# A change to a kernel

A Trainium2 kernel in raw Bass for eight cores. Each change is traced through the code before it is run; then its result is given, and at the end why.

## The inputs

From the reference program:

~~~python
kernel_name = 'mk_decoder_preln_d1_seqx_r2_6950f6'
~~~

The reference program's inputs, by name, type and shape, before any split over the cores:

~~~text
x: float32 [16, 100, 512]
ctx_1024: float32 [16, 722, 512]
L0_attn_qkv_w: float32 [1536, 512]
L0_attn_qkv_b: float32 [1536]
L0_attn_out_w: float32 [512, 512]
L0_attn_out_b: float32 [512]
L0_attn_decay_alpha: float32 [16]
L0_xattn_W_qkv: float32 [512, 1536]
L0_xattn_W_proj: float32 [512, 512]
L0_xattn_b_proj: float32 [512]
L0_ffn_router_w: float32 [16, 512]
L0_ffn_router_b: float32 [16]
L0_ffn_expert_w: float32 [16, 512, 512]
~~~

## The kernel

This version passes the check below. Parts that the changes do not touch are left out, as marked.

~~~python
from contextlib import ExitStack
import concourse.bass as bass
from concourse import mybir
F32 = mybir.dt.float32
F16 = mybir.dt.float16
ALU = mybir.AluOpType
ACT = mybir.ActivationFunctionType
AX = mybir.AxisListType
P = 128
NCORES = 8
B, T, D = 16, 100, 512
LB = B // NCORES
NTK = LB * T
S = 722
H, HD = 16, 32
E = 16
KD = D // P
HB = P // HD
# ... lines 19 to 21 left out
VW = 2 * HD + 1
NU = LB * KD
NSTEP = NU * NC
SROWS = 3 * HD
PADQ = P - T
WS = 64.0
SCALE = float(HD) ** -0.5
# ... lines 29 to 39 left out
PIECES = [("qkv", 0, KD), ("qkv", 1, KD), ("qkv", 2, KD), ("ctx0", 0, KD // 2), ("ctx0", 1, KD // 2), ("xqkv", 1, KD),
          ("xqkv", 2, KD), ("wo", 0, KD), ("xqkv", 0, KD), ("ctx1", 0, KD // 2), ("ctx1", 1, KD // 2), ("wp", 0, KD)]
PIECES += [("expert", e, KD) for e in range(E)]
HALVED = [("qkv", 0), ("qkv", 1), ("qkv", 2), ("xqkv", 1)]
CHUNKS = [(i, kd) for i, (_, _, n) in enumerate(PIECES) for kd in range(n)]
PIECE = {(name, k): i for i, (name, k, _) in enumerate(PIECES)}
def chunks_to(piece):
    return sum(n for _, _, n in PIECES[:piece + 1])
def chunks_of(piece):
    return range(chunks_to(piece) - PIECES[piece][2], chunks_to(piece))
NH = 7
STEPS = [(u, c) for u in range(NU) for c in range(NC)]
STD_AT, NORM_AT, TURN_AT, ROUTE_AT = (5, 2), (5, 3), (5, 4), (6, 0)
def after(step, n):
    return STEPS[STEPS.index(step) + n]
IDLE_AT = {(5, 1): ("T", 0), (5, 2): ("T", 0), (5, 3): ("T", 0), (5, 5): ("R", 0)}
# ... lines 56 to 64 stand in the diff
]
FILL_AT = {}
for _point, _units in (
# ... lines 68 to 74 stand in the diff
    for _k, _unit in enumerate(_units):
        for _part in range(_parts):
            FILL_AT.setdefault(POINTS[_i + _k * _parts + _part], []).append((_unit, _part, _parts))
for _point, _units in (
        ("tail1", [("E", 4)]), ("tail2", [("X", 1)]), ("tail3", [("E", 5)]), ("tail4", [("T", 1), ("E", 6)]),
        ("tail5", [("R", 1)]), ("tail6", [("G", 1), ("I", 1)])):
    FILL_AT[_point] = [(unit, 0, 1) for unit in _units]
EVACUATE_AT = {}
for _point, _units in FILL_AT.items():
    for _unit, _part, _parts in _units:
        if _part == _parts - 1:
            _at = (POINTS + ["tail1"])[POINTS.index(_point) + 1] if _point in POINTS else _point
            EVACUATE_AT.setdefault(_at, []).append(_unit)
FILL = [unit for units in FILL_AT.values() for unit, part, _ in units if part == 0]
# ... lines 89 to 99 stand in the diff
def decoder_layer(nc, x_in, ctx_in, qkv_w, out_w, xqkv_w, xproj_w, router_w, expert_w, qk_bias, row_bias, decay,
                  ident_in, dist_in, ones_in, y_out):
    gate_dram = nc.dram_tensor("gate_scratch", [LB, E, T], F32, kind="Internal").ap()
    with ExitStack() as stack:
        base = -(-nc.sbuf_base // 64) * 64
# ... lines 105 to 115 left out
        def pair(name, shape):
            return at(name + "_hi", shape, F16), at(name + "_lo", shape, F16)
        def ring(name, n, shape, dt):
            return [at(f"{name}{i}", shape, dt) for i in range(n)]
        def sem(name):
            return stack.enter_context(nc.semaphore(name))
# ... lines 122 to 133 left out
        router_raw = at("router_raw", [P, KD, E], F32)
        rT_hi, rT_lo = pair("rT", [P, KD, E])
# ... lines 136 to 142 left out
        att2 = ring("att2", 2, [T, HB, HD], F32)
        av_hi, av_lo = at("av_hi", [T, HB, HD], F32), at("av_lo", [T, HB, HD], F32)
# ... lines 145 to 193 left out
        QS = at("QS", [SROWS + 1, HB, KD, NTK], F16)
# ... lines 195 to 210 left out
        psum = stack.enter_context(nc.psum_tensor("psum", [P, BANKS, 512], F32))
        ident_ld, rows_ld, qkb_ld, dist_ld, router_ld = (
            sem(f"{n}_ld") for n in ("ident", "rows", "qkb", "dist", "router"))
        decay_ld, x_ld = sem("decay_ld"), [sem(f"x_ld{b}") for b in range(LB)]
        half_ld = {PIECE[piece]: sem("half_ld_{}{}".format(*piece)) for piece in HALVED}
        raw_ld = [sem(f"raw_ld{i}") for i in range(NRAW)]
        split_hi, split_lo, split_lo_pool, router_split = (
            sem(n) for n in ("split_hi", "split_lo", "split_lo_pool", "router_split"))
        zeros_set, eps_set, pad_set, ident_set = (sem(f"{n}_set") for n in ("zeros", "eps", "pad", "ident"))
        sp_dve, sp_act, decay_set = sem("sp_dve"), sem("sp_act"), sem("decay_set")
        class Norm:
            def __init__(self, n):
                self.bn, self.var, self.log, self.rec, self.shift, self.xn, self.tr, self.hi, self.lo, self.bias = (
                    sem(f"ln{n}_{s}") for s in ("bn", "var", "log", "rec", "shift", "xn", "tr", "hi", "lo", "bias"))
        ln1, ln2, ln3 = Norm(1), Norm(2), Norm(3)
        ln1_xn1, k_ev, vb_ld = sem("ln1_xn1"), sem("k_ev"), sem("vb_ld")
        qk_mm, qk_ev, v_mm, v_ev = sem("qk_mm"), sem("qk_ev"), sem("v_mm"), sem("v_ev")
        s1_mm, s1_t, s1_max, s1_sub, s1_exp, s1_sum, s1_rec, s1_nrm = (
            sem(f"s1_{n}") for n in ("mm", "t", "max", "sub", "exp", "sum", "rec", "nrm"))
# ... lines 230 to 236 stand in the diff
        nrm, att_rd, at_tr, at_hi, at_lo = sem("nrm"), sem("att_rd"), sem("at_tr"), sem("at_hi"), sem("at_lo")
        lg_set, top_dve, lg_exp, x2e_set = (sem(n) for n in ("lg_set", "top_dve", "lg_exp", "x2e_set"))
        gate_out, gate_ld = sem("gate_out"), [[sem(f"gate_ld{b}_{part}") for part in range(2)] for b in range(LB)]
        half_mm, half_mul, plain_mul = sem("half_mm"), sem("half_mul"), sem("plain_mul")
        e_mm, e_mul, e_add, y_st = sem("e_mm"), sem("e_mul"), sem("e_add"), sem("y_st")
        STACK_DMAS = 3
# ... lines 243 to 271 left out
        def keys_stacked(eng):
            for p in (NU // 2 - 2, NU // 2 - 1):
                eng.wait_ge(ks_ld[p], 16 * STACK_DMAS)
# ... lines 275 to 278 left out
        def split_of(piece):
# ... lines 280 to 282 left out
            if name == "xqkv":
# ... lines 284 to 290 left out
        def split_place_free(eng, piece):
# ... lines 292 to 304 left out
            elif name == "expert":
                last = {1: [("K", KD - 1, 1), ("V", 0, NC - 1)], 2: [("K", NU - 1, 1)], 4: [("V", LB - 1, NC - 1)],
                        5: [("K", NU - 1, 1), ("V", LB - 1, NC - 1)]}[k]
                eng.wait_ge(fill_mm, max(FILL_NO[unit] for unit in last) + 1)
        def first_of_engine(chunk):
            return not any((c in ON_POOL) == (chunk in ON_POOL) for c in chunks_of(CHUNKS[chunk][0]) if c < chunk)
        def weight_scale(piece):
            return 1.0 if PIECES[piece][0].startswith("ctx") else WS
        def split3(hi_a, lo_a, hi_b, lo_b):
            return ((hi_a, hi_b), (hi_a, lo_b), (lo_a, hi_b))
        def bank(i, n=P, cols=512):
# ... lines 316 to 318 left out
        def tokens(b):
            return slice(b * T, b * T + T)
# ... lines 321 to 330 left out
        def _(sp):
            def load(piece):
                if piece >= NRAW:
                    is_split(sp, piece - NRAW)
                name, k, n = PIECES[piece]
                src = {"qkv": qkv_w, "xqkv": xqkv_w, "expert": expert_w, "wo": out_w, "wp": xproj_w,
                       "ctx0": ctx_in[0], "ctx1": ctx_in[1]}[name]
                src = src[k] if name in ("qkv", "xqkv", "expert") else src
                if piece in half_ld:
                    half = slice(0, KD // 2)
                    sp.dma_start(raw_of(piece)[:, half, :], src[:, half, :]).then_inc(half_ld[piece], 16)
                    half = slice(KD // 2, KD)
                    sp.dma_start(raw_of(piece)[:, half, :], src[:, half, :]).then_inc(raw_ld[piece % NRAW], 16)
# ... lines 344 to 346 left out
                sp.dma_start(raw_of(piece), src).then_inc(raw_ld[piece % NRAW], 16)
            for b in range(LB):
                sp.dma_start(X[:, b, :], x_in[:, b, :]).then_inc(x_ld[b], 16)
            sp.dma_start(ident[:], ident_in).then_inc(ident_ld, 16)
            load(0)
            sp.dma_start(decay_row[:], decay).then_inc(decay_ld, 16)
            sp.dma_start(neg_dist[:], dist_in).then_inc(dist_ld, 16)
            load(1)
            sp.dma_start(qkb_col[:], qk_bias).then_inc(qkb_ld, 16)
            load(2)
            sp.dma_start(vb_row, row_bias[:, 0:D]).then_inc(vb_ld, 16)
            for piece in range(3, PIECE["xqkv", 2] + 1):
                load(piece)
            sp.dma_start(rows[:, D:], row_bias[:, D:]).then_inc(rows_ld, 16)
# ... lines 361 to 369 stand in the diff
                    sp.wait_ge(st_mm, (2 * p - 2) * NC)
                two = slice(2 * p % 4, 2 * p % 4 + 2)
                for r, part in enumerate((k_hi, k_hi, k_lo)):
                    sp.dma_start(KS[p % 2][HD * r:HD * r + HD, :, :, :], part[:, two, :]).then_inc(ks_ld[p], 16)
            sp.wait_ge(o1_mm, LB)
            for p in range(2):
                sp.dma_start(KS[p][SROWS:SROWS + 1, :, :, :], ones_in).then_inc(ones_ld, 16)
# ... lines 377 to 384 stand in the diff
                if nxt[0] < len(PIECES):
                    load(nxt[0])
                    nxt[0] += 1
            def send_gates(b):
                filled(sp, ("G", b))
                sp.dma_start(gate_dram[b], gateT[b][:]).then_inc(gate_out, 16)
                sp.wait_ge(gate_out, 16 * (b + 1))
                for part in range(2):
                    es = slice(part * NH, NH if part == 0 else E)
                    sp.dma_start(gateB[:, es, tokens(b)],
                                 gate_dram[b][es, :].partition_broadcast(P)).then_inc(gate_ld[b][part], 16)
# ... lines 396 to 400 left out
            while nxt[0] <= PIECE["expert", NH - 1 + NRAW]:
# ... lines 402 to 405 left out
            for half in range(2):
                sp.wait_ge(e_add, add_no(E - 1) + 1 + half)
                ks = slice(half * KD // 2, (half + 1) * KD // 2)
                sp.dma_start(y_out[:, ks, :], acc[:, ks, :]).then_inc(y_st, 16)
            sp.wait_ge(y_st, 32)
        @block.gpsimd
        def _(pool):
            pool.memset(eps_col[:], LN_EPS).then_inc(eps_set, 1)
            pool.memset(VA[0][:, :, :, HD:HD + 1], 1.0).then_inc(pad_set, 1)
# ... lines 415 to 417 left out
            for j in range(HB):
                pool.tensor_tensor(decay_bias[:, j, :].rearrange("q (f k) -> q f k", f=KD),
                                   neg_dist[:].unsqueeze(1).to_broadcast([T, KD, T]),
                                   rates[:, j, :].unsqueeze(2).to_broadcast([T, KD, T]), ALU.mult).then_inc(decay_set, 1)
# ... lines 422 to 424 left out
            def with_heads(m, column, op):
                b, heads = m // 2, slice(m % 2 * H // 2, (m % 2 + 1) * H // 2)
                pr = probs[b][:].rearrange("q j (f k) -> q (j f) k", f=KD)[:, heads, :]
                return pool.tensor_tensor(pr, pr, column[b][:, heads].unsqueeze(2).to_broadcast([T, H // 2, T]), op)
            def subtract_max(m):
                pool.wait_ge(s1_max, m + 1)
                with_heads(m, sm_max, ALU.add).then_inc(s1_sub, 1)
            def scale_probs(m):
                pool.wait_ge(s1_rec, m + 1)
                with_heads(m, sm_sum, ALU.mult).then_inc(s1_nrm, 1)
            def split(chunk):
                piece, kd = CHUNKS[chunk]
                if chunk not in ON_POOL:
                    return
                if first_of_engine(chunk):
                    split_place_free(pool, piece)
                pool.wait_ge(split_hi, chunk + 1)
                hi, lo = split_of(piece)
                pool.tensor_tensor(lo[:, kd, :], raw_of(piece)[:, kd, :], hi[:, kd, :],
                                   ALU.subtract).then_inc(split_lo_pool, 1)
# ... lines 445 to 452 stand in the diff
            subtract_max(3)
            pool.wait_ge(rows_ld, 16)
            add_bias(ln1, 0, ob_row)
            scale_probs(2)
            add_bias(ln1, 1, ob_row)
            scale_probs(3)
            for k in range(2):
                for chunk in chunks_of(PIECE["ctx1", k]):
                    split(chunk)
            pool.wait_ge(o1_mm, LB)
            pool.memset(VA[1][:, :, :, HD:HD + 1], 1.0).then_inc(pad_set, 1)
# ... lines 464 to 472 left out
            for n in range(NSTEP):
# ... lines 474 to 476 left out
                pool.tensor_tensor(P_lo[r][0:m, 0:HB * T], P32[r][0:m, :], P_hi[r][0:m, 0:HB * T],
                                   ALU.subtract).then_inc(p_los, 1)
                if c == PV_LAG and u > 0:
                    add_parts(u - 1)
                for chunk in SPLIT_AT.get((u, c), []):
                    split(chunk)
# ... lines 483 to 491 left out
            for e in range(NH):
# ... lines 493 to 495 left out
                pool.tensor_tensor(t, t, g, ALU.mult).then_inc(plain_mul, 1)
# ... lines 497 to 503 left out
            for e in FULL[:-1]:
                pool.wait_ge(e_mul, e - NH + 1)
                add_expert(add_no(e), slice(0, NTK))
        @block.scalar
        def _(act):
            def split(chunk):
                piece, kd = CHUNKS[chunk]
                if kd == 0 and piece in half_ld:
                    act.wait_ge(half_ld[piece], 16)
                elif kd == 0 or kd == KD // 2 and piece in half_ld:
                    act.wait_ge(raw_ld[piece % NRAW], 16 * (piece // NRAW + 1))
                if kd == 0:
                    split_place_free(act, piece)
                last = act.activation(split_of(piece)[0][:, kd, :], raw_of(piece)[:, kd, :], ACT.Copy,
                                      scale=weight_scale(piece))
                last.then_inc(split_hi, 1)
            def split_piece(name, k=0):
                for chunk in chunks_of(PIECE[name, k]):
                    split(chunk)
# ... lines 523 to 536 left out
            def split_half(name, k, half):
                for chunk in chunks_of(PIECE[name, k])[half * KD // 2:(half + 1) * KD // 2]:
                    split(chunk)
# ... lines 540 to 543 left out
            split_half("qkv", 0, 0)
            turned_hi(ln1, 1, 3)
            split_half("qkv", 0, 1)
            act.wait_ge(sp_dve, 1)
            act.activation(softplus[:, 1, :], softplus[:, 0, :], ACT.Exp).then_inc(sp_act, 1)
            split_half("qkv", 1, 0)
            act.wait_ge(sp_dve, 2)
            act.activation(softplus[:, 2, :], softplus[:, 1, :], ACT.Ln).then_inc(sp_act, 1)
            split_half("qkv", 1, 1)
            def qk_out(i):
                act.wait_ge(qk_mm, i + 1)
                src = psum[:, 4 + i % 4, 0:NTK]
                turned, done = (qT, qk_ev) if i < KD else (kT, k_ev)
                act.activation(turned[:, i % KD, :], src, ACT.Identity, bias=qkb_col[:, i:i + 1],
                               scale=1.0 / WS).then_inc(done, 1)
            act.wait_ge(qkb_ld, 16)
            qk_out(0)
            qk_out(1)
            split_half("qkv", 2, 0)
# ... lines 563 to 573 stand in the diff
                act.wait_ge(s1_sub, m + 1)
                act.activation(pr, pr, ACT.Exp).then_inc(s1_exp, 1)
            def turned_probs(m):
                b, hf = m // 2, m % 2
                for j2 in range(2):
# ... lines 579 to 584 left out
            def evacuate(point):
                for unit in EVACUATE_AT.get(point, []):
                    i, bk = FILL_NO[unit], fill_bank(unit)
                    if unit[0] not in "KVTE":
                        continue
                    act.wait_ge(fill_mm, i + 1)
                    if unit[0] == "E":
                        e = unit[1]
                        need(act, e_add, e - len(plain) + 1)
                        act.wait_ge(st_mm, (NU - 2) * NC)
                        act.activation(plain[e % len(plain)][:], blocks(bk, width=T), ACT.Copy).then_inc(plain_ev, 1)
                        continue
                    if unit[0] == "K":
                        _, u, hf = unit
                        if u >= 4:
                            act.wait_ge(ks_ld[u // 2 - 2], 16 * STACK_DMAS)
                        act.activation(k_hi[:, u % 4, SH * hf:SH * hf + SH], bank(bk, P, SH), ACT.Copy,
                                       scale=1.0 / WS).then_inc(fill_hi, 1)
                    elif unit[0] == "V":
                        _, b, c = unit
                        if c == 0:
                            act.wait_ge(pad_set, 1 if b == 0 else 2)
                        act.activation(VA[b][0:CS[c], c, :, 0:HD], blocks(bk, CS[c], H, HD), ACT.Copy,
                                       scale=1.0 / WS).then_inc(fill_hi, 1)
# ... lines 609 to 619 stand in the diff
            turned_probs(1)
            exponentials(2)
            evacuate("F5")
            split_piece("wo")
            exponentials(3)
            evacuate("F6")
            attended_hi(0)
            evacuate("F7")
            turned_probs(2)
            split_piece("xqkv", 0)
            evacuate("F8")
            turned_probs(3)
            split_piece("ctx1", 0)
            evacuate("F9")
            split_piece("ctx1", 1)
            attended_hi(1)
            evacuate("F10")
# ... lines 637 to 640 left out
            evacuate("F11")
            for b in range(LB):
                turned_hi(ln2, b, LN2_BANK + b)
            evacuate("F12")
            for f in range(KD):
                act.wait_ge(q_mm, f + 1)
                act.activation(qx_hi[:, f, :], bank(Q_BANKS[f], P, NTK), ACT.Copy, scale=1.0 / WS).then_inc(q_hi, 1)
            evacuate("F13")
            act.wait_ge(ident_ld, 16)
            act.activation(ident16[:], ident[0:T, 0:T], ACT.Copy).then_inc(ident_set, 1)
            def max_out(u):
                b, f = u // KD, u % KD
                act.wait_ge(max_tr, u + 1)
                act.activation(QS[SROWS:SROWS + 1, :, f, tokens(b)],
# ... lines 655 to 663 left out
            for j in range(HB + 1):
                evacuate(f"M{j}")
            max_out(0)
            for n in range(NSTEP):
# ... lines 668 to 675 left out
                evacuate((u, c))
                if c == 5 and u > 0:
                    attended_again_hi(u - 1)
                for chunk in SPLIT_AT.get((u, c), []):
                    split(chunk)
# ... lines 681 to 687 left out
            evacuate("tail1")
            inverse_std(ln3, 1)
            normalised(ln3, 1)
            evacuate("tail3")
            evacuate("tail4")
            gate_exp(1)
            for e in range(NH, E):
                split_piece("expert", e)
        @block.vector
        def _(dve):
            def split(chunk):
                piece, kd = CHUNKS[chunk]
                if chunk in ON_POOL:
                    return
                if first_of_engine(chunk):
                    split_place_free(dve, piece)
                dve.wait_ge(split_hi, chunk + 1)
# ... lines 705 to 710 stand in the diff
            def statistics(st, b):
                dve.bn_stats(stats[:, b, :], X[:, b, :]).then_inc(st.bn, 1)
                dve.wait_ge(st.bn, b + 1)
                dve.bn_aggr(mv[:, b, :], stats[:, b, :]).then_inc(st.var, 1)
            def scale_shift(st, b):
                dve.wait_ge(st.rec, b + 1)
                dve.scalar_tensor_tensor(out=shift[:, b:b + 1], in0=mv[:, b, 0:1], scalar=-1.0, in1=rstd[:, b:b + 1],
                                         op0=ALU.mult, op1=ALU.mult).then_inc(st.shift, 1)
            def turned_lo(st, b, bk):
                dve.wait_ge(st.hi, b + 1)
                dve.scalar_tensor_tensor(out=nT_lo[:, :, tokens(b)], in0=blocks(bk, width=T), scalar=1.0,
                                         in1=nT_hi[:, :, tokens(b)], op0=ALU.mult, op1=ALU.subtract).then_inc(st.lo, 1)
# ... lines 723 to 729 left out
            dve.tensor_scalar(xn[1][:], X[:, 1, :], mv[:, 1, 0:1], rstd[:, 1:2], ALU.subtract, ALU.mult).then_inc(ln1_xn1, 1)
            for b in range(LB):
                turned_lo(ln1, b, 2 + b)
                split(chunks_of(PIECE["qkv", 0])[b])
            dve.wait_ge(decay_ld, 16)
            dve.scalar_tensor_tensor(out=softplus[:, 0, :], in0=decay_row[:], scalar=-1.0, in1=decay_row[:], op0=ALU.mult,
                                     op1=ALU.min).then_inc(sp_dve, 1)
            for kd in range(KD // 2, KD):
                split(chunks_of(PIECE["qkv", 0])[kd])
# ... lines 739 to 744 left out
            split_piece("qkv", 1)
            split_piece("qkv", 2)
            def v_out(b):
                dve.wait_ge(v_mm, b + 1)
                dve.scalar_tensor_tensor(out=V1[b][:], in0=bank(VALUE_BANK + b, T), scalar=1.0 / WS, in1=vb_row, op0=ALU.mult,
                                         op1=ALU.add).then_inc(v_ev, 1)
            def half(hf):
                return slice(hf * H // 2, (hf + 1) * H // 2)
            def by_head(b):
                return probs[b][:].rearrange("q j (f k) -> q (j f) k", f=KD)
            def logits(m):
                b, hf = m // 2, m % 2
                dve.wait_ge(s1_mm, b + 1)
                j, bk = slice(2 * hf, 2 * hf + 2), SCORE_BANK + 2 * hf
                dve.scalar_tensor_tensor(out=probs[b][:, j, :], in0=psum[0:T, bk:bk + 2, 0:KD * T], scalar=SCALE,
                                         in1=decay_bias[:, j, :], op0=ALU.mult, op1=ALU.add).then_inc(s1_t, 1)
            def largest(m):
                b, hf = m // 2, m % 2
                dve.wait_ge(s1_t, m + 1)
                dve.tensor_reduce(sm_max[b][:, half(hf)], by_head(b)[:, half(hf), :], AX.X, ALU.max,
                                  negate=True).then_inc(s1_max, 1)
            def invert_sums(m):
                b, hf = m // 2, m % 2
                dve.wait_ge(s1_exp, m + 1)
                dve.tensor_reduce(sm_sum[b][:, half(hf)], by_head(b)[:, half(hf), :], AX.X, ALU.add).then_inc(s1_sum, 1)
                dve.wait_ge(s1_sum, m + 1)
                dve.reciprocal(sm_sum[b][:, half(hf)], sm_sum[b][:, half(hf)]).then_inc(s1_rec, 1)
            def attended_lo(b):
                dve.wait_ge(o1_hi, b + 1)
                dve.scalar_tensor_tensor(out=attT_lo[:, :, tokens(b)], in0=blocks(ATTEND_BANK + b, width=T), scalar=1.0,
                                         in1=attT_hi[:, :, tokens(b)], op0=ALU.mult, op1=ALU.subtract).then_inc(o1_lo, 1)
            def residual(b, src, bias, done):
                dve.wait_ge(bias, b + 1)
                dve.scalar_tensor_tensor(out=X[:, b, :], in0=src, scalar=1.0 / WS, in1=X[:, b, :], op0=ALU.mult,
                                         op1=ALU.add).then_inc(done, 1)
                dve.wait_ge(done, b + 1)
            def multiply(i, e, src, cols):
# ... lines 782 to 792 left out
                return dve.tensor_tensor(t, src, g, ALU.mult)
            def evacuate(point):
                for unit in EVACUATE_AT.get(point, []):
                    i, bk, kind = FILL_NO[unit], fill_bank(unit), unit[0]
                    if kind == "E":
                        continue
                    if kind in "KVT":
                        dve.wait_ge(fill_hi, TURNED.index(unit) + 1)
                    else:
                        dve.wait_ge(fill_mm, i + 1)
                    if kind == "K":
                        _, u, hf = unit
                        if u >= 4:
                            dve.wait_ge(ks_ld[u // 2 - 2], 16 * STACK_DMAS)
                        cols = slice(SH * hf, SH * hf + SH)
                        last = dve.scalar_tensor_tensor(out=k_lo[:, u % 4, cols], in0=bank(bk, P, SH), scalar=1.0 / WS,
                                                        in1=k_hi[:, u % 4, cols], op0=ALU.mult, op1=ALU.subtract)
                    elif kind == "V":
                        _, b, c = unit
                        va = VA[b][0:CS[c], c, :, :]
                        last = dve.scalar_tensor_tensor(out=va[:, :, HD + 1:VW], in0=blocks(bk, CS[c], H, HD),
                                                        scalar=1.0 / WS, in1=va[:, :, 0:HD], op0=ALU.mult,
                                                        op1=ALU.subtract)
                    elif kind == "T":
                        cols = tokens(unit[1])
                        last = dve.scalar_tensor_tensor(out=nT_lo[:, :, cols], in0=blocks(bk, width=T), scalar=1.0,
                                                        in1=nT_hi[:, :, cols], op0=ALU.mult, op1=ALU.subtract)
                    elif kind == "X":
                        b = unit[1]
                        dve.wait_ge(ln2.bias, b + 1)
                        last = dve.scalar_tensor_tensor(out=X[:, b, :], in0=bank(bk, T), scalar=1.0 / WS,
                                                        in1=X[:, b, :], op0=ALU.mult, op1=ALU.add)
                    elif kind == "R":
                        b = unit[1]
                        dve.wait_ge(rows_ld, 16)
                        last = dve.scalar_tensor_tensor(out=lg[:, b, 0:E], in0=bank(bk, T, E), scalar=1.0 / WS,
                                                        in1=rb_row, op0=ALU.mult, op1=ALU.add)
                    elif kind == "G":
                        last = dve.tensor_copy(gateT[unit[1]][:], bank(bk, E, T))
                    else:
                        keys_stacked(dve)
                        last = dve.tensor_copy(acc[:, :, tokens(unit[1])], blocks(bk, width=T))
                    last.then_inc(fill_free, 1)
                    if kind == "X":
                        filled(dve, unit)
                        statistics(ln3, unit[1])
# ... lines 839 to 857 stand in the diff
            split_piece("xqkv", 2)
            evacuate("F5")
            invert_sums(2)
            evacuate("F6")
            attended_lo(0)
            invert_sums(3)
# ... lines 864 to 874 stand in the diff
            statistics(ln2, 0)
            evacuate("F9")
            attended_lo(1)
            evacuate("F10")
# ... lines 879 to 883 left out
            evacuate("F11")
            for b in range(LB):
                turned_lo(ln2, b, LN2_BANK + b)
            evacuate("F12")
            for f in range(KD):
                dve.wait_ge(q_hi, f + 1)
# ... lines 890 to 895 stand in the diff
                dve.tensor_reduce(negm[:, h:h + 1], psum[0:T, bk:bk + 2, 0:SH], AX.XY, ALU.max,
                                  negate=True).then_inc(max_rd, 1)
            def normalise(u):
                pv = psum[0:T, 6 + u % 2, 0:HB * VW].rearrange("q (j w) -> q j w", w=VW)
                dve.wait_ge(pv_mm, (u + 1) * NC)
                need(dve, att_rd, u)
                dve.reciprocal(rden[:].unsqueeze(2), pv[:, :, HD:HD + 1]).then_inc(nrm, 1)
                dve.wait_ge(nrm, 3 * u + 1)
                scale = rden[:].unsqueeze(2).to_broadcast([T, HB, HD])
                dve.tensor_tensor(av_hi[:], pv[:, :, 0:HD], scale, ALU.mult).then_inc(nrm, 1)
                dve.tensor_tensor(av_lo[:], pv[:, :, HD + 1:VW], scale, ALU.mult).then_inc(nrm, 1)
            def attended_again_lo(u):
                b, f = u // KD, u % KD
                dve.wait_ge(at_hi, u + 1)
                dve.scalar_tensor_tensor(out=attT_lo[:, f, tokens(b)], in0=psum[:, 6 + u % 2, 300:300 + T], scalar=1.0,
                                         in1=attT_hi[:, f, tokens(b)], op0=ALU.mult, op1=ALU.subtract).then_inc(at_lo, 1)
# ... lines 912 to 918 left out
            def largest_logits(b):
# ... lines 920 to 922 left out
                chain(dve.tensor_tensor(ex[:, b, :], lg_b, top8[:, b, 2:3].to_broadcast([T, E]), ALU.subtract))
                chain(dve.match_replace(rep[:, b, :], top8[:, b, :], lg[:, b, :], -BIG))
                chain(dve.tensor_tensor(mask[:, b, :], rep[:, b, 0:E], lg_b, ALU.not_equal))
            def router_softmax(b):
# ... lines 927 to 930 left out
                chain(dve.tensor_tensor(ex_b, ex_b, share(b, 1), ALU.mult))
                chain(dve.tensor_tensor(ex_b, ex_b, mask[:, b, :], ALU.mult))
                chain(dve.tensor_reduce(gsum[:, b, 2:3], ex_b, AX.X, ALU.add))
            def gates(b):
# ... lines 935 to 937 left out
                chain(dve.tensor_tensor(ex_b, ex_b, share(b, 3), ALU.mult))
                chain(dve.tensor_reduce(gsum[:, b, 4:5], ex_b, AX.X, ALU.add))
                chain(dve.tensor_scalar(gsum[:, b, 5:6], gsum[:, b, 4:5], EPS, WS, ALU.max, ALU.mult))
                chain(dve.reciprocal(gsum[:, b, 6:7], gsum[:, b, 5:6]))
                chain(dve.tensor_tensor(gate[:, b, :], ex_b, share(b, 6), ALU.mult))
            def residual_with_router(b):
                dve.tensor_scalar(gsum[:, b, 5:6], gsum[:, b, 4:5], EPS, None, ALU.mult).then_inc(x2e_set, 1)
                dve.wait_ge(x2e_set, 2 * b + 1)
                dve.tensor_scalar(x2e[b][:], X[:, b, :], gsum[:, b, 5:6], None, ALU.add).then_inc(x2e_set, 1)
            for j in range(HB):
                maximum(j)
                evacuate(f"M{j}")
            evacuate("M4")
            for n in range(NSTEP):
                u, c = n // NC, n % NC
                r, m = n % PR, CS[c]
                if c < HB and u + 1 < NU:
                    maximum((u + 1) * HB + c)
                if c == PV_LAG and u > 0:
                    normalise(u - 1)
# ... lines 958 to 964 stand in the diff
                if (u, c) == after(ROUTE_AT, 1):
                    largest_logits(0)
                if (u, c) == after(ROUTE_AT, 2):
                    router_softmax(0)
# ... lines 969 to 974 left out
            evacuate("tail2")
            scale_shift(ln3, 1)
            evacuate("tail4")
            evacuate("tail5")
# ... lines 979 to 982 left out
            evacuate("tail6")
            for e in range(NH, NH + 3):
                split_piece("expert", e)
# ... lines 986 to 988 left out
            for e in range(NH + 3, NH + 6):
                split_piece("expert", e)
            for e in FULL:
                if e + 6 < E:
                    split_piece("expert", e + 6)
                bk = EBANKS[(e - NH) % 4]
                if e < E - 1:
                    dve.wait_ge(e_mm, e - NH + 1)
                    src = psum[:, bk:bk + 2, 0:2 * NTK].rearrange("p k (f t) -> p k f t", f=2)
                    multiply(add_no(e), e, src, slice(0, NTK)).then_inc(e_mul, 1)
            for half in range(2):
                dve.wait_ge(e_mm, len(FULL) + half)
                g = gateB[:, E - 1, :].unsqueeze(1).to_broadcast([P, 2, NTK])
                ks = slice(2 * half, 2 * half + 2)
# ... lines 1003 to 1005 left out
                src = psum[:, EBANKS[(len(FULL) - 1) % 4] + half, 0:2 * NTK].rearrange("p (f t) -> p f t", f=2)
                dve.tensor_tensor(t, src, g, ALU.mult).then_inc(e_mul, 1)
                dve.wait_ge(e_mul, len(FULL) + half)
# ... lines 1009 to 1011 left out
        def _(pe):
            def product(dst, stationary, moving, arrive=None, part=0, parts=1):
                n = 0
                for kd in range(KD):
                    if arrive is not None and n * parts // (3 * KD) == part:
                        arrive(kd)
                    for a, b in split3(*stationary(kd), *moving(kd)):
                        if n * parts // (3 * KD) == part:
# ... lines 1020 to 1029 left out
            def arriving(name, k=0):
                return lambda kd: is_split(pe, PIECE[name, k], kd)
# ... lines 1032 to 1041 left out
            def rows_of(i, part=0, parts=1):
                w, f = i // KD, slice(i % KD * P, i % KD * P + P)
                return product(psum[:, 4 + i % 4, 0:NTK], lambda kd: (wqkv_hi[:, w, kd, f], wqkv_lo[:, w, kd, f]),
                               lambda kd: (nT_hi[:, kd, :], nT_lo[:, kd, :]),
                               arriving("qkv", w) if i % KD == 0 else None, part, parts)
# ... lines 1047 to 1057 left out
            def scores(b):
                for f in range(KD):
                    for j in range(HB):
                        r = slice(HD * j, HD * j + HD)
# ... lines 1062 to 1074 left out
            def attend(b):
                pe.wait_ge(pT_ev, 4 * b + 4)
                pe.wait_ge(v_ev, b + 1)
                for f in range(KD):
                    for j in range(HB):
                        h = f * HB + j
                        mm = pe.matmul(psum[HD * j:HD * j + HD, ATTEND_BANK + b, f * T:f * T + T],
                                       V1[b][:, h * HD:h * HD + HD], pT[b][:, j, f * T:f * T + T], start=True, stop=True)
# ... lines 1083 to 1089 left out
            def expert(e, dst, cols, half_done=None, part=0, parts=1):
                hi, lo = ew[e % ESLOTS]
                mm = None
                for nb in range(KD):
                    if nb * parts // KD != part:
                        continue
                    n = slice(nb * P, nb * P + P)
# ... lines 1097 to 1101 left out
            def fill(point):
                for unit, part, parts in FILL_AT.get(point, []):
# ... lines 1104 to 1106 left out
                    if kind == "K":
                        _, u, hf = unit
                        b, f = u // KD, slice(u % KD * P, u % KD * P + P)
                        cols = slice(SH * hf, SH * hf + SH)
                        is_split(pe, PIECE[f"ctx{b}", 1])
                        is_split(pe, PIECE["xqkv", 1])
                        mm = product(bank(bk, P, SH), lambda kd: (wx[1][0][:, kd, f], wx[1][1][:, kd, f]),
                                     lambda kd: (ctx_hi[b][:, kd, cols], ctx_lo[b][:, kd, cols]), None, part, parts)
                    elif kind == "V":
                        _, b, c = unit
                        cols = slice(c * P, c * P + CS[c])
                        is_split(pe, PIECE[f"ctx{b}", 1])
                        is_split(pe, PIECE["xqkv", 2])
                        mm = product(bank(bk, CS[c]), lambda kd: (ctx_hi[b][:, kd, cols], ctx_lo[b][:, kd, cols]),
                                     lambda kd: (wx[2][0][:, kd, :], wx[2][1][:, kd, :]), None, part, parts)
                    elif kind == "X":
                        b = unit[1]
                        is_split(pe, PIECE["wp", 0])
                        mm = product(bank(bk, T), lambda kd: (attT_hi[:, kd, tokens(b)], attT_lo[:, kd, tokens(b)]),
                                     lambda kd: (wop_hi[:, kd, :], wop_lo[:, kd, :]),
                                     lambda kd: pe.wait_ge(at_lo, b * KD + kd + 1), part, parts)
# ... lines 1128 to 1130 left out
                    elif kind == "R":
                        b = unit[1]
                        filled(pe, ("T", b))
                        pe.wait_ge(router_split, 2)
                        mm = product(bank(bk, T, E), lambda kd: (nT_hi[:, kd, tokens(b)], nT_lo[:, kd, tokens(b)]),
                                     lambda kd: (rT_hi[:, kd, :], rT_lo[:, kd, :]))
# ... lines 1137 to 1143 left out
                    else:
                        e = unit[1]
                        filled(pe, ("T", 0))
                        is_split(pe, PIECE["expert", e])
                        mm = expert(e, lambda nb: psum[:, bk, nb * T:nb * T + T], tokens(0), None, part, parts)
                    if part == parts - 1:
# ... lines 1150 to 1157 left out
            fill("F1")
# ... lines 1159 to 1184 left out
            for f in range(KD):
                w = slice(f * P, f * P + P)
                product(bank(Q_BANKS[f], P, NTK), lambda kd: (wx[0][0][:, kd, w], wx[0][1][:, kd, w]),
                        lambda kd: (nT_hi[:, kd, :], nT_lo[:, kd, :]),
                        arriving("xqkv", 0) if f == 0 else None).then_inc(q_mm, 1)
            fill("F13")
            def scores_for_max(h):
                u = h // HB
# ... lines 1193 to 1198 stand in the diff
                    mm = pe.matmul(bank(max_bank(h) + i, T, SH), QS[0:SROWS, j, f, tokens(b)],
                                   KS[u // 2 % 2][0:SROWS, j, u % 2, SH * i:SH * i + SH], start=True, stop=True)
                mm.then_inc(max_mm, 1)
            def turn_max(u):
# ... lines 1203 to 1209 left out
            def weighted_values(n):
# ... lines 1211 to 1215 left out
                if f == 0:
                    filled(pe, ("V", b, c))
# ... lines 1218 to 1220 left out
                for j in range(HB):
                    h, o, q = f * HB + j, j * VW, slice(j * T, j * T + P)
                    pe.matmul(psum[:, 6 + u % 2, o:o + VW], P_hi[r][0:m, q], VA[b][0:m, c, h, :],
                              start=(c == 0 and j == 0), stop=False, skip_group_check=True)
                    mm = pe.matmul(psum[:, 6 + u % 2, o:o + HD + 1], P_lo[r][0:m, q], VA[b][0:m, c, h, 0:HD + 1],
                                   start=False, stop=(c == NC - 1), skip_group_check=True)
                mm.then_inc(pv_mm, 1)
            def turn_attended(u):
                pe.wait_ge(att_rd, u + 1)
                pe.transpose(psum[:, 6 + u % 2, 300:300 + T], att2[u % 2][:].rearrange("q j d -> q (j d)"),
                             ident[0:T, 0:T]).then_inc(at_tr, 1)
# ... lines 1232 to 1238 stand in the diff
            turn_max(0)
            fill("M4")
            pe.wait_ge(ones_ld, 32)
            for n in range(NSTEP):
# ... lines 1243 to 1247 left out
                for j in range(HB):
                    mm = pe.matmul(psum[0:m, 4 + n % 2, j * T:j * T + T],
                                   KS[u // 2 % 2][:, j, u % 2, c * P:c * P + m], QS[:, j, f, tokens(b)],
# ... lines 1251 to 1272 left out
            for e in range(NH):
# ... lines 1274 to 1279 left out
                is_split(pe, PIECE["expert", e])
                expert(e, lambda nb: psum[:, bk, nb * T:nb * T + T], tokens(1)).then_inc(half_mm, 1)
            for i, e in enumerate(FULL):
# ... lines 1283 to 1290 left out
                is_split(pe, PIECE["expert", e])
                expert(e, lambda nb: psum[:, bk + nb // 2, nb % 2 * NTK:nb % 2 * NTK + NTK], slice(0, NTK),
                       e_mm if e == E - 1 else None).then_inc(e_mm, 1)
def kernel(x, ctx_1024, L0_attn_qkv_w, L0_attn_qkv_b, L0_attn_out_w, L0_attn_out_b, L0_attn_decay_alpha,
# ... lines 1295 to 1305 left out
    def heads_inside(w):
        return np.asarray(w).reshape(D, KD, HB, HD).transpose(0, 1, 3, 2).reshape(D, D)
    qkv_b = np.asarray(L0_attn_qkv_b)
    xq, xk, xv = np.split(np.asarray(L0_xattn_W_qkv), 3, axis=1)
# ... lines 1310 to 1336 left out
~~~

## The check

Each version is built for the chip and then run in the instruction-level simulator with its race detector on. The run must end, and the outputs must be finite and agree with the reference within bounds. A version can fail by a data race, a semaphore race, a deadlock, NaN or inf, wrong values, a read of memory that it has not written, or a refusal by the build. The simulator fills memory that was never written with NaN and refuses most reads of bytes that still belong to an earlier tile.

## Change 1, to the kernel above

~~~diff
--- before.py
+++ after.py
@@ -56,9 +56,10 @@
 IDLE_TAIL = {"tail4": (("T", 1), 10), "tail6": (("G", 1), 8)}
 POINTS = [f"M{j}" for j in range(HB + 1)] + STEPS
 DEALT = [
-    ("M0", 2, [("K", 5, 0), ("K", 5, 1)]),
-    ("M4", 1, [("V", 1, 0)]),
-    ((0, 0), 3, [("K", 6, 0), ("K", 6, 1), ("K", 7, 0), ("K", 7, 1)]),
+    ("M0", 2, [("K", 4, 1), ("K", 5, 0)]),
+    ("M4", 1, [("K", 5, 1)]),
+    ((0, 0), 2, [("V", 1, 0), ("K", 6, 0), ("K", 6, 1)]),
+    ((1, 0), 3, [("K", 7, 0), ("K", 7, 1)]),
     ((2, 0), 3, [("V", 1, 1), ("V", 1, 2), ("V", 1, 3), ("V", 1, 4), ("V", 1, 5)]), ((4, 3), KD, [("X", 0)]),
     (TURN_AT, 1, [("T", 0)]), (ROUTE_AT, 1, [("R", 0)]), ((6, 1), 2, [("E", 0), ("E", 1), ("E", 2)]),
     ((7, 1), 1, [("G", 0), ("I", 0)]), ((7, 3), 2, [("E", 3)]),
@@ -68,7 +69,7 @@
         ("F1", [("K", 0, 0)]), ("F2", [("K", 0, 1)]), ("F3", [("K", 1, 0)]), ("F4", [("K", 1, 1)]), ("F5", [("K", 2, 0)]),
         ("F6", [("K", 2, 1)]), ("F7", [("V", 0, 0)]), ("F8", [("V", 0, 1)]), ("F9", [("V", 0, 2)]), ("F10", [("V", 0, 3)]),
         ("F11", [("V", 0, 4), ("K", 3, 0)]), ("F12", [("K", 3, 1)]),
-        ("F13", [("V", 0, 5), ("K", 4, 0), ("K", 4, 1)])):
+        ("F13", [("V", 0, 5), ("K", 4, 0)])):
     FILL_AT[_point] = [(unit, 0, 1) for unit in _units]
 for _first, _parts, _units in DEALT:
     _i = POINTS.index(_first)
@@ -89,11 +90,15 @@
 FILL_NO = {unit: i for i, unit in enumerate(FILL)}
 TURNED = [u for u in FILL if u[0] in "KVT"]
 LATER = [u for u in FILL if u[0] != "E"]
-SPLIT_AT = {}
+SPLIT_AT, SPLIT_LO_AT = {}, {}
 ON_POOL = {i for i, (piece, _) in enumerate(CHUNKS) if PIECES[piece][0].startswith("ctx")}
 for _unit, _piece in enumerate([PIECE["wp", 0]] + [PIECE["expert", e] for e in range(NH)]):
-    for _c, _chunk in zip((2, 3, 4, 5) if _unit == KD else (1, 3, 4, 5), chunks_of(_piece)):
+    _hi = {4: (2, 3, 4, 5), 5: (1, 4, 5, 5)}.get(_unit, (1, 2, 3, 5))
+    _lo = {4: ((4, 4), (4, 4), (4, 5), (5, 2)), 5: ((5, 4), (5, 5), (6, 1), (6, 2)), 6: ((6, 4), (6, 5), (6, 5), (7, 1)),
+           7: ((7, 2), (7, 4), (7, 4), (7, 5))}.get(_unit, ((_unit, 2), (_unit, 4), (_unit, 4), (_unit + 1, 1)))
+    for _c, _point, _chunk in zip(_hi, _lo, chunks_of(_piece)):
         SPLIT_AT.setdefault((_unit, _c), []).append(_chunk)
+        SPLIT_LO_AT.setdefault(_point, []).append(_chunk)
 HALF_BANKS = (2, 3, 4, 5, 6, 7, 2)
 FULL = list(range(NH, E))
 EBANKS = (0, 4, 6, 2)
@@ -230,7 +235,7 @@
         pT_tr, pT_ev, o1_mm, o1_hi, o1_lo = sem("pT_tr"), sem("pT_ev"), sem("o1_mm"), sem("o1_hi"), sem("o1_lo")
         out_mm, res1, q_mm, q_hi, q_lo = sem("out_mm"), sem("res1"), sem("q_mm"), sem("q_hi"), sem("q_lo")
         fill_mm, fill_hi, fill_free, plain_ev = sem("fill_mm"), sem("fill_hi"), sem("fill_free"), sem("plain_ev")
-        ones_ld, qs_ld = sem("ones_ld"), sem("qs_ld")
+        ones_ld, qs_ld = sem("ones_ld"), [sem(f"qs_ld{i}") for i in range(2)]
         ks_ld = [sem(f"ks_ld{p}") for p in range(NU // 2)]
         max_mm, max_rd, max_tr, max_ev = sem("max_mm"), sem("max_rd"), sem("max_tr"), sem("max_ev")
         st_mm, p_exp, p_los, pv_mm = sem("st_mm"), sem("p_exp"), sem("p_los"), sem("pv_mm")
@@ -361,9 +366,11 @@
             sp.dma_start(router_raw[:], router_w).then_inc(router_ld, 16)
             for piece in range(PIECE["wo", 0], PIECE["ctx1", 1] + 1):
                 load(piece)
-            def stack_queries():
+            def stack_queries(i):
+                f = (slice(0, 1), slice(1, KD))[i]
+                sp.wait_ge(q_lo, f.stop)
                 for r, part in enumerate((qx_hi, qx_lo, qx_hi)):
-                    sp.dma_start(QS[HD * r:HD * r + HD, :, :, :], part[:]).then_inc(qs_ld, 16)
+                    sp.dma_start(QS[HD * r:HD * r + HD, :, f, :], part[:, f, :]).then_inc(qs_ld[i], 16)
             def stack_keys(p):
                 filled(sp, ("K", 2 * p + 1, 1))
                 if p >= 2:
@@ -377,8 +384,8 @@
             stack_keys(0)
             load(PIECE["wp", 0])
             load(PIECE["expert", 0])
-            sp.wait_ge(q_lo, KD)
-            stack_queries()
+            stack_queries(0)
+            stack_queries(1)
             stack_keys(1)
             nxt = [PIECE["expert", 1]]
             def load_next():
@@ -445,8 +452,7 @@
             for k in range(2):
                 for chunk in chunks_of(PIECE["ctx0", k]):
                     split(chunk)
-            subtract_max(0)
-            subtract_max(1)
+                subtract_max(k)
             scale_probs(0)
             scale_probs(1)
             subtract_max(2)
@@ -563,11 +569,9 @@
             qk_out(2)
             qk_out(3)
             split_half("qkv", 2, 1)
-            qk_out(4)
-            qk_out(5)
+            for i in range(KD, 2 * KD):
+                qk_out(i)
             split_piece("ctx0", 0)
-            qk_out(6)
-            qk_out(7)
             split_piece("ctx0", 1)
             def exponentials(m):
                 pr = probs[m // 2][:, m % 2 * HB // 2:(m % 2 + 1) * HB // 2, :]
@@ -609,11 +613,11 @@
                     else:
                         act.activation(nT_hi[:, :, tokens(unit[1])], blocks(bk, width=T), ACT.Copy).then_inc(fill_hi, 1)
             split_piece("xqkv", 1)
+            exponentials(0)
             split_piece("xqkv", 2)
+            exponentials(1)
             evacuate("F1")
-            exponentials(0)
             evacuate("F2")
-            exponentials(1)
             evacuate("F3")
             turned_probs(0)
             evacuate("F4")
@@ -705,6 +709,9 @@
                 hi, lo = split_of(piece)
                 dve.scalar_tensor_tensor(out=lo[:, kd, :], in0=raw_of(piece)[:, kd, :], scalar=weight_scale(piece),
                                          in1=hi[:, kd, :], op0=ALU.mult, op1=ALU.subtract).then_inc(split_lo, 1)
+            def split_half(name, k, half):
+                for chunk in chunks_of(PIECE[name, k])[half * KD // 2:(half + 1) * KD // 2]:
+                    split(chunk)
             def split_piece(name, k=0):
                 for chunk in chunks_of(PIECE[name, k]):
                     split(chunk)
@@ -839,19 +846,20 @@
             dve.wait_ge(decay_set, HB)
             logits(0)
             logits(1)
-            split_piece("xqkv", 1)
             largest(0)
+            split_half("xqkv", 1, 0)
             largest(1)
+            split_half("xqkv", 1, 1)
+            invert_sums(0)
             logits(2)
             logits(3)
-            evacuate("F1")
             dve.wait_ge(vb_ld, 16)
             v_out(0)
+            evacuate("F1")
+            v_out(1)
             evacuate("F2")
-            v_out(1)
-            invert_sums(0)
+            invert_sums(1)
             evacuate("F3")
-            invert_sums(1)
             largest(2)
             evacuate("F4")
             largest(3)
@@ -864,11 +872,6 @@
             split_piece("wo")
             evacuate("F7")
             evacuate("F8")
-            dve.wait_ge(router_ld, 16)
-            dve.tensor_scalar(rT_hi[:], router_raw[:], WS, None, ALU.mult).then_inc(router_split, 1)
-            dve.wait_ge(router_split, 1)
-            dve.scalar_tensor_tensor(out=rT_lo[:], in0=router_raw[:], scalar=WS, in1=rT_hi[:], op0=ALU.mult,
-                                     op1=ALU.subtract).then_inc(router_split, 1)
             split_piece("xqkv", 0)
             dve.wait_ge(out_mm, 1)
             residual(0, bank(OUT_BANK, T), ln1.bias, res1)
@@ -890,6 +893,11 @@
                 dve.scalar_tensor_tensor(out=qx_lo[:, f, :], in0=bank(Q_BANKS[f], P, NTK), scalar=1.0 / WS,
                                          in1=qx_hi[:, f, :], op0=ALU.mult, op1=ALU.subtract).then_inc(q_lo, 1)
             evacuate("F13")
+            dve.wait_ge(router_ld, 16)
+            dve.tensor_scalar(rT_hi[:], router_raw[:], WS, None, ALU.mult).then_inc(router_split, 1)
+            dve.wait_ge(router_split, 1)
+            dve.scalar_tensor_tensor(out=rT_lo[:], in0=router_raw[:], scalar=WS, in1=rT_hi[:], op0=ALU.mult,
+                                     op1=ALU.subtract).then_inc(router_split, 1)
             def maximum(h):
                 dve.wait_ge(max_mm, h + 1)
                 bk = max_bank(h)
@@ -958,7 +966,7 @@
                 evacuate((u, c))
                 if c == 5 and u > 0:
                     attended_again_lo(u - 1)
-                for chunk in SPLIT_AT.get((u, c), []):
+                for chunk in SPLIT_LO_AT.get((u, c), []):
                     split(chunk)
                 if (u, c) == STD_AT:
                     scale_shift(ln3, 0)
@@ -1193,6 +1201,8 @@
                 b, f, j = u // KD, u % KD, h % HB
                 if j == 0:
                     pe.wait_ge(ks_ld[u // 2], 16 * STACK_DMAS)
+                if h == HB:
+                    pe.wait_ge(qs_ld[1], 16 * STACK_DMAS)
                 need(pe, max_rd, h if h >= HB else h - HB + 2)
                 need(pe, max_ev, u)
                 for i in range(2):
@@ -1232,7 +1242,8 @@
             def warm_until(unit, n):
                 filled(pe, FILL[FILL_NO[unit] - 2])
                 keep_warm(fill_bank(unit), wop_hi, n)
-            pe.wait_ge(qs_ld, 16 * STACK_DMAS)
+            pe.wait_ge(q_lo, KD)
+            pe.wait_ge(qs_ld[0], 16 * STACK_DMAS)
             for j in range(HB):
                 scores_for_max(j)
                 fill(f"M{j}")
~~~

### Trace

1. The diff, in order.
 - DEALT and F13: K(4,1) goes from F13 to M0, K(5,0) to M2, K(5,1) to M4, V(1,0) to (0,0); K(6,x) take 2 parts. Fill banks, fill_mm, fill_free.
 - SPLIT_AT and the new SPLIT_LO_AT: hi split points (ACT) and lo split points (DVE).
 - `qs_ld` becomes a list of two; `stack_queries(i)` sends QS in two column groups after q_lo.
 - Pool: subtract_max(k) moves between ctx0 splits.
 - ACT: qk_out(4..7) run together; exponentials(0) and (1) move before F1.
 - DVE: a new split_half; softmax, v_out and F1 to F3 are reordered; the router split moves after F13.
 - PE: waits on q_lo, qs_ld[0] and qs_ld[1].

2. Does the fill order change? FILL runs by insertion. The old tail of F13 plus the deal is V(0,5), K(4,0), K(4,1), K(5,0), K(5,1), V(1,0), K(6,0), K(6,1), K(7,0), K(7,1), V(1,1). The new list concatenates to the same sequence. So FILL_NO, TURNED and LATER are unchanged, and counts such as `FILL_NO[unit]` in the waits still match.

3. Points by hand, with NC = 6 (722 = 5*128 + 82). K(4,1) occupies M0 and M1 and is evacuated at M2; K(5,0) M2, M3, evacuated at M4; K(5,1) M4, evacuated at (0,0); V(1,0) (0,0), (0,1), evacuated at (0,2); K(6,0) to (0,4); K(6,1) to (1,0); K(7,0) uses (1,0) to (1,2), evacuated at (1,3); K(7,1) at (2,0). V(1,1) begins at (2,0) as before.
 Does a fill wait for an evacuation that follows it? With two units in flight, as `FILL[FILL_NO[unit] - 2]` in warm_until suggests, K(6,0) at (0,2) needs K(5,1), evacuated at (0,0); K(6,1) at (0,4) needs V(1,0) at (0,2); K(7,1) at (1,3) needs K(6,1) at (1,0). All are earlier. The bank function and PE's own wait are left out. With two parts, `n * parts // (3 * KD)` gives 6 products each, 12 in all, so the accumulation group is still whole.

4. Key buffers. k_hi has slots u % 4. K(4,1) and K(5,x) overwrite slots 0 and 1 after `ks_ld[u // 2 - 2]` = ks_ld[0]; K(6,x) and K(7,x) wait ks_ld[1]. stack_keys(1) comes on SP right after stack_queries(1), which only needs q_lo 4 from DVE, ahead of `evacuate("F13")`. No cycle. V(1,0) still waits `pad_set` 2 on ACT at c == 0.

5. Split order. Unit 0 lo: (0,2), (0,4), (0,4), (1,1); unit 1 starts at (1,2). Unit 3 ends at (4,1), unit 4 is (4,4), (4,4), (4,5), (5,2); unit 5 (5,4), (5,5), (6,1), (6,2); unit 6 (6,4) to (7,1); unit 7 (7,2) to (7,5). The points rise with chunk number, so the counting of split_lo stays in chunk order. Hi points also rise, and each precedes or equals its lo point: unit 5 hi 1, 4, 5, 5 against lo (5,4), (5,5), (6,1), (6,2). DVE still has `dve.wait_ge(split_hi, chunk + 1)`.
 Pool looks up SPLIT_AT, but only ctx chunks are ON_POOL, so nothing is lost there.

6. Consumers of the later lo halves. X(0) at (4,3) needs wp, done (1,1). E(0) to E(2) run from (6,1) to (7,0) and need experts 0 to 2, done by (4,1). E(3) at (7,3) needs (5,2); E(4) in tail1 needs (6,2); E(5) in tail3 needs (7,1); E(6) in tail4 needs (7,5). Each has `is_split(pe, PIECE["expert", e])`.
 Place reuse: expert 4 waits V(1,5), finished at (4,2), before (5,1); expert 2 waits K(7,1), finished at (1,5), before (3,1).
 Could SP stall on a late lo half before a stack_keys that PE needs? stack_keys(2) serves u = 4, whose maxima start at (3,0); stack_keys(3) serves (5,0). A stall would need SP to load behind expert 1 or expert 3 first. The order of these calls and NRAW are left out, so this stays a small residue, not a finding.

7. stack_queries. f is 0:1 or 1:4, with `sp.wait_ge(q_lo, f.stop)`: 1, then 4. DVE's q_lo for f follows `dve.wait_ge(q_hi, f + 1)`, so both qx_hi and qx_lo of the sent columns are written. Shapes: QS[32, 4, 1, 200] from part[128, 1, 200], 25600 elements each; then 32*4*3*200 = 128*3*200. Partition order hd*HB + j agrees with dim order (hd, j), as heads_inside lays it out. Partition stays dim 0 on both sides.
 Three DMAs per semaphore give 48 = 16 * STACK_DMAS. The Trainium skill's DMA page says only the full count means all data landed; each wait takes the full 48, and the two groups do not share a semaphore.

8. Readers of QS. PE's first maxima h = 0..3 have u = 0, f = 0, covered by qs_ld[0]. At h == 4, u = 1, f = 1, PE waits qs_ld[1]. All later h follow on PE's queue, and the score matmuls of u = 0 read only f = 0. Unit 4 returns to f = 0. Row 96 is written by ACT in other partitions.
 The old wait also implied q_lo 4, so that the Q banks were read out before the max banks were written; `pe.wait_ge(q_lo, KD)` restores that.
 Does the early first group overwrite anything still read? It starts while PE multiplies f = 1..3 from nT and wx[0]. Whether QS shares bytes with another buffer is left out; nothing printed shows it.

9. Softmax order. DVE: logits(0), (1), largest(0), half of xqkv1, largest(1), other half, invert_sums(0). The latter waits s1_exp 1: ACT exponentials(0) follows split_piece("xqkv", 1) and waits s1_sub 1, which Pool gives after ctx0 part 0 and s1_max 1. ACT has issued qk_out(4..7) and both ctx0 splits by then. None of these waits for a later DVE step. exponentials(1) needs s1_max 2, given before invert_sums(0).
 scores(1) must free logits(2): it needs s1_t 2, set early; logits(2) preceded F1 before as well.

10. v_out and fills. DVE: v_out(0), F1, v_out(1), F2, invert_sums(1), F3. F2 needs no evacuation, F3 needs F1 only. A cycle would need v(1) on PE behind F4; PE's order there is left out, and nothing suggests it. invert_sums(1) waits s1_exp 2, issued by ACT before F1's evacuation. ACT's turned_probs(0) needs scale_probs on Pool, fed by s1_rec, 1 early and 2 before F3. The cycle question closes on the printed queues.

11. Router. rT is written after F13 with `dve.wait_ge(router_ld, 16)` and router_split 1 between write and read; its reader R(0) at (6,0) waits router_split 2. Both operands are SBUF. split_half on DVE is defined before its use in the same block.

12. Weighing: order, counts and shapes agree everywhere printed. The riskiest new access is the maxima of u = 1 reading QS columns of the second group, closed by `pe.wait_ge(qs_ld[1], 16 * STACK_DMAS)`. What remains is an unseen overlay of QS or SP's load order. The forecast is a pass.

Verdict before the run: it passes the check (chance of passing: 85 in 100).

### Result

The version passed the check. It also gave the right result on a Trainium2 chip.

## Why change 1 passed

A near version failed with a data race:

~~~text
PsumBankConflict: PSUM bank conflict (core 0): PE WRITE(psum) and the earlier Activation READ(psum) both use PSUM bank 3, partitions 0-31, and nothing orders them: the earlier instruction is Activation instruction #90 and engine PE is only synchronized with Activation instructions through #89.
Prior Instruction I-710 : ACT Activation wait:S[q_mm]>=2 out=[dt.float16@qx_hi_60_set+200:[[800, 128], [1, 200]]] in=[dt.float32@psum_set+1536:[[4096, 128], [1, 200]], 0, 0.015625, 0] func=ActivationFunctionType.Copy  update:S[q_hi]++1
[cut]
~~~

From that version to this one:

~~~diff
--- before.py
+++ after.py
@@ -1243,4 +1243,5 @@
                 filled(pe, FILL[FILL_NO[unit] - 2])
                 keep_warm(fill_bank(unit), wop_hi, n)
+            pe.wait_ge(q_lo, KD)
             pe.wait_ge(qs_ld[0], 16 * STACK_DMAS)
             for j in range(HB):
~~~

The weak place is PE's start on the maxima. The change lets SP stack the first query columns after `q_lo` 1, so `qs_ld[0]` alone implies only one drained Q bank. The old single `qs_ld` was sent after `sp.wait_ge(q_lo, KD)`, so its count implied all four.

The near version lacks only `pe.wait_ge(q_lo, KD)`. Its message shows ACT reading `psum_set+1536`, which is bank 3 (1536 / 512), into `qx_hi+200`, so f = 1, after `q_mm` 2. PE is ordered only through Activation #89, and that read is #90. The PE write is not named; likely it is a `scores_for_max` matmul, issued behind that wait. The later `qs_ld[1]` wait stands at `h == HB`, too late for the first four heads.

With the added line PE waits for four `q_lo` counts. Each is a DVE read of the bank made after `dve.wait_ge(q_hi, f + 1)`, so both engines have left all Q banks.

The deciding rule comes from the message and the PSUM skill page: two engines on one bank and quadrant need an order. The near version was not run on a chip.

The trace in hindsight. The forecast was right. Step 8 decided it: it saw that the old wait "also implied q_lo 4" and that `pe.wait_ge(q_lo, KD)` restores it, which is what the near run confirms. Step 12 nevertheless names the `qs_ld[1]` read as riskiest.

Step 10 is false in "closes on the printed queues": PE's lines after `fill("F1")`, up to the Q products, are left out. Its "F2 needs no evacuation" and step 9's "needs s1_t 2" are guesses about unprinted PE waits.

Steps 3 and 6 also rested on left-out lines (the fill wait, NRAW and SP's load calls). The recounted fill points, split points and shapes agree. The pass settles the doubts about deadlock and a QS overlay for the simulator, and the chip run gave the right result.

To carry over. When one load semaphore is split so that a consumer can start earlier, list everything the old full wait implied, such as PSUM banks drained by ACT and DVE before PE rewrites them, and check that another wait still gives it.
